# A change to a kernel

A Trainium2 kernel in raw Bass. Each change is traced through the code before it is run; then its result is given, and at the end why.

## The inputs

The reference program's inputs, by name, type and shape:

~~~text
L0_attn_hidden_states: float32 [2, 512, 512]
L0_attn_in_proj_w: float32 [18560, 512]
L0_attn_conv_w: float32 [10240, 1, 4]
L0_attn_conv_b: float32 [10240]
L0_attn_dt_bias: float32 [128]
L0_attn_A_log: float32 [128]
L0_attn_D: float32 [128]
L0_attn_norm_weight: float32 [8192]
L0_attn_out_proj_w: float32 [512, 8192]
L0_ffn_W: float32 [512, 512]
L0_ffn_b: float32 [512]
L0_ffn_A: float32 [64, 512]
L0_ffn_B: float32 [512, 64]
L0_ffn_gate_w: float32 [4, 512]
L0_ffn_gate_b: float32 [4]
~~~

## The kernel

This version passes the check below. Parts that the changes do not touch are left out, as marked.

~~~python
from contextlib import ExitStack
import numpy as np
import concourse.bass as bass
from concourse import mybir
F32 = mybir.dt.float32
F32R = mybir.dt.float32r
ALU = mybir.AluOpType
ACT = mybir.ActivationFunctionType
AXX = mybir.AxisListType.X
P = 128
NB, L, HID = 2, 512, 512
HEADS, HD, STATE, GROUPS, TAPS = 128, 64, 128, 8, 4
INTER = HEADS * HD
GN = GROUPS * STATE
KT = HID // P
NJ = L // P
NS = NJ - 1
STEPS = INTER // P
PER_GROUP = STEPS // GROUPS
EPS = 1e-5
RANKS = (8, 16, 32, 64)
MAXR = RANKS[-1]
NR = len(RANKS)
AG = MAXR + NR
UNITS = 2 * GROUPS + STEPS
LOADS = GROUPS + STEPS
NPAR = 7
SERIES = [1.0 / (2 * k + 1) for k in range(8)]
# ... lines 29 to 31 left out
PRO_DVE_VAR = 2 * NJ + 1
PRO_DVE_XN = PRO_DVE_VAR + NJ
PRO_DVE_XT = PRO_DVE_XN + NJ
PRO_DVE_ABS = PRO_DVE_XT + 2
PRO_DVE_AG = PRO_DVE_ABS + 2
PRO_DVE_SC = PRO_DVE_AG + 4
PRO_DVE_CS = PRO_DVE_SC + 15
PRO_DVE_DTT = PRO_DVE_CS + 1
PRO_DVE_UM = PRO_DVE_DTT + 16
PRO_DVE_DTD = PRO_DVE_UM + 1
PRO_DVE_UT = PRO_DVE_DTD + 1
PRO_DVE = PRO_DVE_UT + NJ
CONST, SCALED = 6, 3
CR = 4
def mixer_kernel(nc, x, w_step, w_bc, w_dt, w_out, par, headpar, w_ffn, w_ag, w_b, b_ffn, b_gate, out):
    with ExitStack() as ctx:
        def sb(name, shape, dt=F32):
            return ctx.enter_context(nc.sbuf_tensor(name, shape, dt))
        def sem(name):
            return ctx.enter_context(nc.semaphore(name))
        cs_dram = nc.dram_tensor("cs_rows", [NB, HEADS, L], F32, kind="Internal").ap()
        ec_dram = nc.dram_tensor("ec_rows", [NB, HEADS, L], F32, kind="Internal").ap()
        ident = sb("ident", [P, P])
        causal = sb("causal", [P, P])
        ones = sb("ones", [P, 1])
        chunked = sb("chunked", [P, L])
        par_sb = sb("par_sb", [P, UNITS, NPAR])
        hp = sb("hp", [P, 2])
        nA = sb("nA", [P, 2])
        w_b_sb = sb("w_b_sb", [MAXR, HID])
        b_row = sb("b_row", [P, HID])
        bg_row = sb("bg_row", [P, NR])
        minus_half = sb("minus_half", [P, NJ])
        xTh = sb("xTh", [P, NB, KT, L], F32R)
        xTl = sb("xTl", [P, NB, KT, L], F32R)
        gt = sb("gt", [P, GROUPS, L])
# ... lines 68 to 87 left out
        S = sb("S", [P, NS, P])
# ... lines 89 to 125 left out
        def bank(name):
            return ctx.enter_context(nc.psum_tensor(name, [P, L], F32))
        bo = [bank(f"bo{j}") for j in range(NJ)]
        bh, bg, bt, by = bank("bh"), bank("bg"), bank("bt"), bank("by")
        bank_b, bank_c = (bh, bt), (bg, by)
        ld_const, const_ok, scaled = sem("ld_const"), sem("const_ok"), sem("scaled")
        ld_x, ld_pw = [sem(f"ld_x{i}") for i in range(NB)], sem("ld_pw")
        ld_raw = [sem(f"ld_raw{i}") for i in range(2)]
        ld_rawo = [sem(f"ld_rawo{i}") for i in range(2)]
        ld_cs = [sem(f"ld_cs{i}") for i in range(2)]
        ld_ec = [sem(f"ld_ec{i}") for i in range(2)]
        st_cs, st_out = sem("st_cs"), sem("st_out")
        pv, pa, pp, pe_ = sem("pro_dve"), sem("pro_act"), sem("pro_pool"), sem("pro_pe")
        a_tap, a_th, a_tg, a_rl, a_ex, a_s1, a_xh, a_sq, a_wh, a_wn, a_woh, a_bt = (sem(n) for n in (
            "a_tap", "a_th", "a_tg", "a_rl", "a_ex", "a_s1", "a_xh", "a_sq", "a_wh", "a_wn", "a_woh", "a_bt"))
        p_wl, p_wol, p_xl, p_sqa, p_rr = (sem(n) for n in ("p_wl", "p_wol", "p_xl", "p_sqa", "p_rr"))
        v_tap, v_h2, v_x, v_xd, v_m, v_s, v_y1, v_off, v_add, v_xg, v_sg, v_g, v_ms, v_acc = (sem(n) for n in (
            "v_tap", "v_h2", "v_x", "v_xd", "v_m", "v_s", "v_y1", "v_off", "v_add", "v_xg", "v_sg", "v_g", "v_ms",
            "v_acc"))
        t_b, t_c, t_gm, t_bt, t_hs, t_g, t_t, t_st, t_d, t_off, t_out, t_ss = (sem(n) for n in (
            "t_b", "t_c", "t_gm", "t_bt", "t_hs", "t_g", "t_t", "t_st", "t_d", "t_off", "t_out", "t_ss"))
        def did(n, per=1, k=None):
            return n * per + (CR + (per if k is None else k))
        def landed(n):
            return 16 * (n // 2 + 1)
        def squares(b, m):
            return CR + (b * STEPS + m + 1) - (b * STEPS + m) // PER_GROUP - 1
        def start(eng, sems):
            for s in sems:
                eng.sem_inc(s, CR)
        def has(m):
            return 0 <= m < STEPS
        def chunk(c):
            return slice(P * c, P * (c + 1))
        block = ctx.enter_context(nc.Block())
        @block.sync
        def _(sp):
            def load_x(b):
                sp.dma_start(acc[:, b], x[b].rearrange("(j p) d -> p j d", p=P)).then_inc(ld_x[b], 16)
            load_x(0)
            sp.dma_start(par_sb[:, :, :], par).then_inc(ld_const, 16)
            sp.dma_start(hp[:, :], headpar).then_inc(ld_const, 16)
            sp.dma_start(w_b_sb[:, :], w_b).then_inc(ld_const, 16)
            sp.dma_start(b_row[:, :], b_ffn.unsqueeze(0).broadcast_to([P, HID])).then_inc(ld_const, 16)
            sp.dma_start(bg_row[:, :], b_gate.unsqueeze(0).broadcast_to([P, NR])).then_inc(ld_const, 16)
            def load_pair(n, src):
                sp.wait_ge(p_wl, did(n - 2))
                sp.dma_start(raw[:, n % 2, :], src).then_inc(ld_raw[n % 2], 16)
            for b in range(NB):
                sp.wait_ge(p_wol, did(b * STEPS - 1))
                sp.dma_start(raw_o[:, 0, :], w_dt).then_inc(ld_pw, 16)
                sp.dma_start(raw_o[:, 1, 0:KT * AG], w_ag).then_inc(ld_pw, 16)
                sp.wait_ge(t_d, did(b * STEPS - 1))
                sp.dma_start(raw_f, w_ffn).then_inc(ld_pw, 16)
                for g in range(GROUPS):
                    load_pair(b * LOADS + g, w_bc[g])
                    if b == 0 and g == 1:
                        load_x(1)
                sp.wait_ge(pv, b * PRO_DVE + PRO_DVE_CS)
                sp.dma_start(cs_dram[b], csT).then_inc(st_cs, 16)
                sp.wait_ge(pa, b * PRO_ACT + ACT_E)
                sp.dma_start(ec_dram[b], ecT).then_inc(st_cs, 16)
                sp.wait_ge(st_cs, b * 32 + 32)
                for m in range(-2, STEPS):
                    n = b * STEPS + m
                    if has(m + 2):
                        load_pair(b * LOADS + GROUPS + m + 2, w_step[m + 2])
                    if has(m):
                        sp.wait_ge(p_wol, did(n - 2))
                        sp.dma_start(raw_o[:, m % 2, :], w_out[m]).then_inc(ld_rawo[m % 2], 16)
                    if has(m + 1):
                        sp.wait_ge(a_ex, did(n - 1))
                        sp.dma_start(cs_row[:, (m + 1) % 2, :, :].rearrange("p h l -> p (h l)"),
                                     cs_dram[b:b + 1, 2 * m + 2:2 * m + 4, :].rearrange("a h l -> a (h l)")
                                     .broadcast_to([P, 2 * L])).then_inc(ld_cs[(m + 1) % 2], 16)
                    if has(m):
                        sp.wait_ge(v_off, did(n - 2))
                        for h in range(2):
                            sp.dma_start(ec_row[HD * h:HD * (h + 1), m % 2, :],
                                         ec_dram[b, 2 * m + h:2 * m + h + 1, P:L].broadcast_to([HD, NS * P])) \
                                .then_inc(ld_ec[m % 2], 16)
                sp.wait_ge(v_acc, did(b * GROUPS + (GROUPS - 1), NJ))
                sp.dma_start(out[b].rearrange("(j p) d -> p j d", p=P), acc[:, b, :, :]).then_inc(st_out, 16)
            sp.wait_ge(st_out, NB * 16)
        @block.scalar
        def _(act):
            start(act, (a_tap, a_th, a_tg, a_rl, a_ex, a_s1, a_xh, a_sq, a_wh, a_wn, a_woh, a_bt))
            act.wait_ge(ld_const, 80)
            act.activation(nA[:, 0:1], hp[:, 1:2], ACT.Exp).then_inc(scaled, 1)
            def split_hi(n):
                act.wait_ge(ld_raw[n % 2], landed(n))
                act.activation(wh[:, n % 2, :], raw[:, n % 2, :], ACT.Copy).then_inc(a_wh, 1)
            def last_tap(un, u, src):
                act.wait_ge(v_h2, did(un - 2))
                act.activation(cv[:, u, :], src[:, :], ACT.Identity, bias=par_sb[:, un % UNITS, TAPS:TAPS + 1],
                               scale=par_sb[:, un % UNITS, TAPS - 1:TAPS]).then_inc(a_tap, 1)
            def tanh_conv(un, u, dst):
                act.wait_ge(v_tap, did(un, 3))
                act.activation(dst[:, :], cv[:, u, :], ACT.Tanh, scale=0.5).then_inc(a_th, 1)
            def rises(b, m, h):
                for j in range(NJ):
                    e = act.activation(mt[:, m % 2, h, chunk(j)], cs_row[:, m % 2, h, chunk(j)], ACT.Relu,
                                       bias=cs_tok[:, b, j, 2 * m + h:2 * m + h + 1], scale=-1.0)
                e.then_inc(a_rl, 1)
            for b in range(NB):
                act.wait_ge(ld_pw, b * 48 + 48)
                act.wait_ge(t_out, did(b * STEPS - 1))
                act.activation(woh[:, 0, :], raw_o[:, 0, :], ACT.Copy).then_inc(pa, 1)
                act.activation(woh[:, 1, 0:KT * AG], raw_o[:, 1, 0:KT * AG], ACT.Copy).then_inc(pa, 1)
                act.activation(whf[b], raw_f, ACT.Copy).then_inc(pa, 1)
                for g in range(2):
                    split_hi(b * LOADS + g)
# ... lines 238 to 241 left out
                act.wait_ge(pv, b * PRO_DVE + PRO_DVE_ABS)
                act.activation(de, dab, ACT.Exp, scale=-1.0).then_inc(pa, 1)
                act.wait_ge(pv, b * PRO_DVE + PRO_DVE_SC)
                act.activation(ex[:, :, :], sc[:, :, :], ACT.Exp).then_inc(pa, 1)
# ... lines 246 to 251 left out
                for g in range(GROUPS + 1):
                    if g < GROUPS:
                        act.wait_ge(t_b, did(b * GROUPS + g))
                        last_tap(b * UNITS + 2 * g, 0, bank_b[g % 2])
                        act.wait_ge(t_c, did(b * GROUPS + g))
                        last_tap(b * UNITS + 2 * g + 1, 1, bank_c[g % 2])
                    if g < GROUPS:
                        split_hi(b * LOADS + g + 2)
                    if g < GROUPS:
                        tanh_conv(b * UNITS + 2 * g, 0, bank_b[g % 2])
                        tanh_conv(b * UNITS + 2 * g + 1, 1, bank_c[g % 2])
                    if g >= 1:
                        act.wait_ge(t_bt, did(b * GROUPS + g - 1))
                        act.activation(btok[:, g - 1], bo[3][:, 0:NS * P].rearrange("p (c k) -> p c k", c=NS),
                                       ACT.Copy).then_inc(a_bt, 1)
                    if g == 4:
                        act.wait_ge(pe_, b * PRO_PE + PE_CS)
                        act.activation(cs_tok[:, b], bo[0][:, :].rearrange("p (j h) -> p j h", j=NJ), ACT.Copy)
                        act.activation(dt_tok[:, b], bo[1][:, :].rearrange("p (j h) -> p j h", j=NJ), ACT.Copy) \
                            .then_inc(pa, 1)
                    if g == 5:
                        act.wait_ge(pe_, b * PRO_PE + PE_TABD)
                        act.activation(dd_tok[:, b], bo[0][:, 0:NS * P].rearrange("p (j h) -> p j h", j=NS), ACT.Copy)
                        act.activation(cd_bc[:, b], bo[1][:, 0:(NS - 1) * P].rearrange("p (j h) -> p j h", j=NS - 1),
                                       ACT.Copy).then_inc(pa, 1)
                for m in range(-2, STEPS + 2):
                    n, un, u = b * STEPS + m, b * UNITS + 2 * GROUPS + m, m % 2
                    if has(m - 2):
                        act.wait_ge(v_xg, did(n - 2))
                        act.wait_ge(t_out, did(n - 4))
                        act.activation(xh[:, u, :], xg[:, u, :], ACT.Copy).then_inc(a_xh, 1)
                        if (m - 2) % PER_GROUP == 0:
                            act.wait_ge(t_ss, did((n - 2) // PER_GROUP - 1))
                            act.activation(sqa[:, :], xg[:, u, :], ACT.Square).then_inc(a_sq, 1)
                        else:
                            act.wait_ge(p_sqa, squares(b, m - 3))
                            act.activation(sq[:, :], xg[:, u, :], ACT.Square).then_inc(a_sq, 1)
                    if has(m):
                        act.wait_ge(ld_cs[u], landed(n))
# ... lines 291 to 294 left out
                    if has(m - 1):
                        act.wait_ge(t_st, did(n - 1))
                        act.wait_ge(t_off, did(n - 2))
                        act.activation(S[:, 0, :], bt[:, 0:P], ACT.Copy).then_inc(a_s1, 1)
                    if has(m):
                        rises(b, m, 1)
                        tanh_conv(un, u, bh)
                        act.wait_ge(a_rl, did(n, 2))
                        act.activation(mt[:, u], mt[:, u], ACT.Exp, scale=-1.0).then_inc(a_ex, 1)
                    if has(m - 1):
                        act.wait_ge(ld_rawo[1 - u], landed(n - 1))
                        act.activation(raw_o[:, 1 - u, :], raw_o[:, 1 - u, :], ACT.Identity,
                                       scale=par_sb[:, 2 * GROUPS + m - 1, 6:7]).then_inc(a_wn, 1)
                    if has(m):
                        act.wait_ge(t_g, did(n))
                        act.wait_ge(v_sg, did(n - 1))
                        act.activation(tg[:, :], bg[:, :], ACT.Tanh, scale=0.5).then_inc(a_tg, 1)
                    if has(m - 1):
                        act.wait_ge(a_wn, did(n - 1))
                        act.wait_ge(t_out, did(n - 3))
                        act.activation(woh[:, 1 - u, :], raw_o[:, 1 - u, :], ACT.Copy).then_inc(a_woh, 1)
                    if m >= 0 and has(m + 2):
                        act.wait_ge(t_g, did(n))
                        split_hi(b * LOADS + GROUPS + m + 2)
        @block.gpsimd
        def _(pool):
            start(pool, (p_wl, p_wol, p_xl, p_sqa, p_rr))
            pool.memset(ident[:, :], 0.0).then_inc(const_ok, 1)
            pool.memset(causal[:, :], 0.25).then_inc(const_ok, 1)
            pool.memset(ones[:, :], 1.0).then_inc(const_ok, 1)
            pool.memset(minus_half[:, :], -0.5).then_inc(const_ok, 1)
            pool.memset(chunked[:, :], 1.0).then_inc(const_ok, 1)
            pool.wait_ge(const_ok, 5)
            pool.affine_select(out=ident[:, :], in_=ident[:, :], compare_op=ALU.not_equal, fill=1.0, base=0,
                               pattern=[[-1, P]], channel_multiplier=1)
            pool.affine_select(out=causal[:, :], in_=causal[:, :], compare_op=ALU.is_ge, fill=0.0, base=0,
                               pattern=[[1, P]], channel_multiplier=-1)
            pool.memset(chunked[:, :].rearrange("p (j c) -> p j c", j=NJ)[:, :, 0:1], 0.0).then_inc(const_ok, 1)
            def scale_consts():
                pool.wait_ge(scaled, 1)
                pool.tensor_scalar(nA[:, 1:2], nA[:, 0:1], -1.0, 1.0, ALU.mult, ALU.mult).then_inc(scaled, 1)
                pool.tensor_scalar(par_sb[:, :, 5:6], par_sb[:, :, 5:6], 0.5, 1.0, ALU.mult, ALU.mult) \
                    .then_inc(scaled, 1)
            def pieces(width):
                return [slice(c, c + 256) for c in range(0, width, 256)]
            def split_lo(n):
                pool.wait_ge(a_wh, did(n))
                for part in pieces(2 * KT * P):
                    e = pool.tensor_tensor(wl[:, n % 2, part], raw[:, n % 2, part], wh[:, n % 2, part].bitcast(F32),
                                           ALU.subtract)
                e.then_inc(p_wl, 1)
            def rms(g):
                pool.wait_ge(v_ms, did(g))
                pool.tensor_tensor(rr[:, :], ms[:, :], minus_half[:, :], ALU.pow).then_inc(p_rr, 1)
            for b in range(NB):
                pool.wait_ge(pv, b * PRO_DVE + PRO_DVE_VAR)
                pool.tensor_tensor(rstd[:, :], ve[:, :], minus_half[:, :], ALU.pow).then_inc(pp, 1)
                if b == 0:
                    pool.wait_ge(ld_const, 80)
                    scale_consts()
                pool.wait_ge(pa, b * PRO_ACT + ACT_FFN)
                pool.tensor_tensor(wol[:, 0, :], raw_o[:, 0, :], woh[:, 0, :].bitcast(F32), ALU.subtract) \
                    .then_inc(pp, 1)
                pool.tensor_tensor(wol[:, 1, 0:KT * AG], raw_o[:, 1, 0:KT * AG],
                                   woh[:, 1, 0:KT * AG].bitcast(F32), ALU.subtract).then_inc(pp, 1)
                pool.tensor_tensor(wlf[b], raw_f, whf[b].bitcast(F32), ALU.subtract).then_inc(pp, 1)
                for g in range(GROUPS):
                    split_lo(b * LOADS + g)
                    if g == 1:
                        pool.wait_ge(pv, b * PRO_DVE + PRO_DVE_XN)
                        for j in range(NJ):
                            e = pool.tensor_tensor(acc[:, b, j, :], acc[:, b, j, :], b_row[:, :], ALU.add)
                        e.then_inc(pp, 1)
                for m in range(-2, STEPS + 2):
                    n, u = b * STEPS + m, m % 2
                    if m - 2 >= PER_GROUP and (m - 2) % PER_GROUP == 0:
                        rms((n - 2) // PER_GROUP - 1)
                    if has(m - 2):
                        pool.wait_ge(a_xh, did(n - 2))
                        for part in pieces(L):
                            e = pool.tensor_tensor(xl[:, u, part], xg[:, u, part], xh[:, u, part].bitcast(F32),
                                                   ALU.subtract)
                        e.then_inc(p_xl, 1)
                        if (m - 2) % PER_GROUP:
                            pool.wait_ge(a_sq, did(n - 2))
                            pool.wait_ge(p_sqa, squares(b, m - 3))
                            for part in pieces(L):
                                e = pool.tensor_tensor(sqa[:, part], sqa[:, part], sq[:, part], ALU.add)
                            e.then_inc(p_sqa, 1)
                    if has(m - 1):
                        pool.wait_ge(a_woh, did(n - 1))
                        for part in pieces(HID):
                            e = pool.tensor_tensor(wol[:, 1 - u, part], raw_o[:, 1 - u, part],
                                                   woh[:, 1 - u, part].bitcast(F32), ALU.subtract)
                        e.then_inc(p_wol, 1)
                    if has(m + 2):
                        split_lo(b * LOADS + GROUPS + m + 2)
                rms(b * GROUPS + (GROUPS - 1))
        @block.tensor
        def _(pe):
            start(pe, (t_b, t_c, t_gm, t_bt, t_hs, t_g, t_t, t_st, t_d, t_off, t_out, t_ss))
            pe.wait_ge(const_ok, CONST)
            def three(dst, lhs, rhs, stop=True):
                pairs = [(lhs[a], rhs[c]) for a, c in ((0, 0), (0, 1), (1, 0))]
                for n, (a, c) in enumerate(pairs):
                    for k in range(KT):
                        mm = pe.matmul(dst, a(k), c(k), start=(n == 0 and k == 0),
                                       stop=(stop and n == 2 and k == KT - 1))
                return mm
            def weights(w, u, kind):
                return lambda k: w[:, u, (kind * KT + k) * P:(kind * KT + k + 1) * P]
            def tokens(t, b, j=None):
                return lambda k: t[:, b, k, :] if j is None else t[:, b, k, chunk(j)]
            def project(dst, b, u, kind):
                return three(dst[:, :], (weights(wh, u, kind), weights(wl, u, kind)), (tokens(xTh, b), tokens(xTl, b)))
            for b in range(NB):
                pe.wait_ge(v_acc, did(b * GROUPS - 1, NJ))
                pe.wait_ge(pv, b * PRO_DVE + PRO_DVE_XN)
                for j in range(NJ):
# ... lines 414 to 417 left out
                pe.wait_ge(pp, b * PRO_POOL + POOL_DT)
                pe.wait_ge(v_sg, did(b * STEPS - 1))
                three(bg[:, :], tuple((lambda k, w=w: w[:, 0, chunk(k)]) for w in (woh, wol)),
                      (tokens(xTh, b), tokens(xTl, b))).then_inc(pe_, 1)
                pe.wait_ge(pp, b * PRO_POOL + POOL_AG)
                pe.wait_ge(v_h2, did(b * UNITS - 1))
                for j in range(NJ):
                    mm = three(bh[:, AG * j:AG * (j + 1)], (tokens(xTh, b, j), tokens(xTl, b, j)),
# ... lines 426 to 432 left out
                for g in range(GROUPS + 1):
                    if g < GROUPS:
                        pe.wait_ge(p_wl, did(b * LOADS + g))
                        if g == 0:
                            pe.wait_ge(pv, b * PRO_DVE + PRO_DVE_AG)
                        elif g == 1:
                            pe.wait_ge(v_off, did(b * STEPS - 1))
                        else:
                            pe.wait_ge(v_h2, did(b * UNITS + 2 * g - 4))
                        project(bank_b[g % 2], b, g % 2, 0).then_inc(t_b, 1)
                        if g == 1:
                            pe.wait_ge(pv, b * PRO_DVE + PRO_DVE_UT)
                        elif g >= 2:
                            pe.wait_ge(v_h2, did(b * UNITS + 2 * g - 3))
                        project(bank_c[g % 2], b, g % 2, 1).then_inc(t_c, 1)
                    if g == 0:
                        pe.wait_ge(pv, b * PRO_DVE + PRO_DVE_UM)
                        pe.wait_ge(v_ms, did(b * GROUPS - 1))
                        for j in range(NJ):
                            mm = pe.transpose(by[0:MAXR, chunk(j)], um[:, j, :], ident[:, :])
# ... lines 453 to 462 left out
                    if g == 5:
                        pe.wait_ge(pa, b * PRO_ACT + ACT_TAB)
                        for c in range(NS):
                            pe.transpose(bo[0][:, chunk(c)], dtd[:, chunk(c)], ident[:, :])
                        for c in range(1, NS):
                            mm = pe.matmul(bo[1][:, chunk(c - 1)],
                                           ecT[:, P * c + P - 1:P * c + P].broadcast_to([P, P]),
                                           ident[:, :], start=True, stop=True)
                        mm.then_inc(pe_, 1)
                    if g >= 1:
                        n, u = b * GROUPS + g - 1, (g - 1) % 2
                        if g == 1:
                            pe.wait_ge(pv, b * PRO_DVE + PRO_DVE)
                        pe.wait_ge(v_h2, did(b * UNITS + 2 * g - 1))
                        pe.wait_ge(v_g, did(n - 1))
                        for j in range(NJ):
                            mm = pe.matmul(bo[2][:, chunk(j)], h2[:, u, chunk(j)], ct[:, g - 1, chunk(j)],
                                           start=True, stop=True)
                        mm.then_inc(t_gm, 1)
                        pe.wait_ge(a_bt, did(n - 1))
                        for c in range(NS):
                            mm = pe.transpose(bo[3][:, chunk(c)], h2[:, u, chunk(c)], ident[:, :])
                        mm.then_inc(t_bt, 1)
                for m in range(STEPS + 2):
                    n, un, u = b * STEPS + m, b * UNITS + 2 * GROUPS + m, m % 2
                    if has(m):
                        pe.wait_ge(p_wl, did(b * LOADS + GROUPS + m))
                        pe.wait_ge(v_h2, did(un - 1 if m else un - 4))
                        project(bh, b, u, 0).then_inc(t_hs, 1)
                    if has(m - 1):
                        g = (m - 1) % GROUPS
                        pe.wait_ge(v_xd, did(n - 1))
                        pe.wait_ge(v_x, did(n - 1))
                        if m == 1:
                            pe.wait_ge(a_bt, did(b * GROUPS + (GROUPS - 1)))
                        for c in range(NS):
                            mm = pe.matmul(bt[:, chunk(c)], btok[:, g, c, :], xd[:, c, :], start=True, stop=True)
                        mm.then_inc(t_st, 1)
                        pe.wait_ge(v_m, did(n - 1))
                        pe.wait_ge(v_xg, did(n - 2))
                        if m - 1 >= PER_GROUP and (m - 3) % PER_GROUP == PER_GROUP - 1:
                            pe.wait_ge(v_ms, did((n - 3) // PER_GROUP))
                        for j in range(NJ):
                            for h in range(2):
# ... lines 507 to 509 left out
                    if has(m):
                        pe.wait_ge(v_sg, did(n - 1))
                        if m == 0:
                            pe.wait_ge(v_h2, did(un - 3))
                        project(bg, b, u, 1).then_inc(t_g, 1)
                    if has(m - 1):
                        pe.wait_ge(v_s, did(n - 1, 4))
                        for c in range(NS):
                            mm = pe.matmul(bt[:, chunk(c)], S[:, c, :], ct[:, g, chunk(c + 1)], start=True, stop=True)
                        mm.then_inc(t_off, 1)
                    if has(m - 2):
                        first = (m - 2) % PER_GROUP == 0
                        pe.wait_ge(p_xl, did(n - 2))
                        pe.wait_ge(p_wol, did(n - 2))
                        if m == 2:
                            pe.wait_ge(a_bt, did(b * GROUPS + (GROUPS - 1)))
                            pe.wait_ge(v_g, did(b * GROUPS + (GROUPS - 1)))
                        for j in range(NJ):
                            if first and m > 2:
                                pe.wait_ge(v_acc, did((n - 2) // PER_GROUP - 1, NJ, j + 1))
                            for k, (a, c) in enumerate(((xh, woh), (xh, wol), (xl, woh))):
                                mm = pe.matmul(bo[j][:, :], a[:, u, chunk(j)], c[:, u, :], start=(first and k == 0),
                                               stop=False, skip_group_check=True)
                        mm.then_inc(t_out, 1)
                    if has(m):
                        pe.wait_ge(v_h2, did(un))
                        pe.wait_ge(v_off, did(n - 1))
                        for j in range(NJ):
                            mm = pe.transpose(bt[:, chunk(j)], h2[:, u, chunk(j)], ident[:, :])
                        mm.then_inc(t_t, 1)
                    if has(m - 2) and (m - 2) % PER_GROUP == PER_GROUP - 1:
                        pe.wait_ge(p_sqa, squares(b, m - 2))
                        pe.wait_ge(v_xg, did(min(n - 1, b * STEPS + STEPS - 1)))
                        for j in range(NJ):
                            mm = pe.matmul(by[:, j:j + 1], sqa[:, chunk(j)], ones[:, 0:1], start=True, stop=True)
                        mm.then_inc(t_ss, 1)
        @block.vector
        def _(dve):
            start(dve, (v_tap, v_h2, v_x, v_xd, v_m, v_s, v_y1, v_off, v_add, v_xg, v_sg, v_g, v_ms, v_acc))
            def tap(un, u, src, k):
                if k == 1:
                    dve.wait_ge(a_tap, did(un))
                else:
                    dve.wait_ge(v_tap, did(un, 3, k - 1))
                dve.scalar_tensor_tensor(out=cv[:, u, k:], in0=src[:, 0:L - k],
                                         scalar=par_sb[:, un % UNITS, TAPS - 1 - k:TAPS - k], in1=cv[:, u, k:],
                                         op0=ALU.mult, op1=ALU.add).then_inc(v_tap, 1)
            def silu_conv(un, u, src, dst):
                dve.wait_ge(a_th, did(un))
                dve.scalar_tensor_tensor(out=dst, in0=src[:, :], scalar=1.0, in1=cv[:, u, :],
                                         op0=ALU.add, op1=ALU.mult).then_inc(v_h2, 1)
            def mean_square(g):
                dve.wait_ge(t_ss, did(g))
                dve.tensor_scalar(ms[:, :], by[:, 0:NJ], 1.0 / (INTER // GROUPS), 4 * EPS, ALU.mult, ALU.add) \
                    .then_inc(v_ms, 1)
            def add_group(b, g):
                dve.wait_ge(p_rr, did(g))
                dve.wait_ge(t_out, did(g * PER_GROUP + (PER_GROUP - 1)))
                for j in range(NJ):
                    dve.scalar_tensor_tensor(out=acc[:, b, j, :], in0=bo[j][:, :], scalar=rr[:, j:j + 1],
                                             in1=acc[:, b, j, :], op0=ALU.mult, op1=ALU.add).then_inc(v_acc, 1)
            def next_state(b, i, c):
                for h in range(2):
                    cols = slice(HD * h, HD * (h + 1))
                    dve.scalar_tensor_tensor(out=S[:, c, cols], in0=S[:, c - 1, cols],
                                             scalar=cd_bc[:, b, c - 1, 2 * i + h:2 * i + h + 1],
                                             in1=bt[:, P * c + HD * h:P * c + HD * (h + 1)],
                                             op0=ALU.mult, op1=ALU.add).then_inc(v_s, 1)
            def prologue(b):
                done = [0]
                def tick(ins):
                    done[0] += 1
                    ins.then_inc(pv, 1)
                def link(ins):
                    tick(ins)
                    dve.wait_ge(pv, b * PRO_DVE + done[0])
# ... lines 586 to 594 left out
                dve.wait_ge(pp, b * PRO_POOL + POOL_RSTD)
                dve.wait_ge(v_m, did(b * STEPS - 1))
                for j in range(NJ):
                    link(dve.tensor_scalar(xn[:, j, :], acc[:, b, j, :], mv[:, j, 0:1], rstd[:, j:j + 1],
# ... lines 599 to 604 left out
                assert done[0] == PRO_DVE_XT
                dve.wait_ge(const_ok, CONST)
                dve.wait_ge(scaled, SCALED)
                dve.wait_ge(pe_, b * PRO_PE + PE_DT)
                dve.wait_ge(a_ex, did(b * STEPS - 1))
                dve.wait_ge(a_sq, did(b * STEPS - 1))
                dve.wait_ge(p_xl, did(b * STEPS - 1))
                dve.wait_ge(t_ss, did(b * GROUPS - 1))
                link(dve.tensor_scalar(dv, bg[:, :], hp[:, 0:1], None, ALU.add))
# ... lines 614 to 667 left out
            for b in range(NB):
                prologue(b)
                for g in range(GROUPS + 1):
                    un = b * UNITS + 2 * g
                    if g < GROUPS:
                        for k in range(1, TAPS):
                            tap(un, 0, bank_b[g % 2], k)
                        for k in range(1, TAPS):
                            tap(un + 1, 1, bank_c[g % 2], k)
                    if g == 1:
                        dve.wait_ge(pe_, b * PRO_PE + PE_LORA)
                        dve.wait_ge(pp, b * PRO_POOL + POOL_ACC)
                        for j in range(NJ):
                            dve.tensor_tensor(acc[:, b, j, :], bo[j][:, :], acc[:, b, j, :], ALU.add).then_inc(pv, 1)
                    if g < GROUPS:
                        silu_conv(un, 0, bank_b[g % 2], h2[:, g % 2, :])
                        silu_conv(un + 1, 1, bank_c[g % 2], ct[:, g, :])
                    if g >= 1:
                        dve.wait_ge(t_gm, did(b * GROUPS + g - 1))
                        dve.tensor_tensor(gt[:, g - 1, :].rearrange("p (j c) -> p j c", j=NJ),
                                          bo[2][:, :].rearrange("p (j c) -> p j c", j=NJ),
                                          causal[:, :].unsqueeze(1).broadcast_to([P, NJ, P]), ALU.mult) \
                            .then_inc(v_g, 1)
                for m in range(STEPS + 2):
                    n, un, u = b * STEPS + m, b * UNITS + 2 * GROUPS + m, m % 2
                    ended = (n - 2) // PER_GROUP - 1 if m - 2 >= PER_GROUP and (m - 2) % PER_GROUP == 0 else None
                    if ended is not None:
                        mean_square(ended)
                    heads = slice(2 * m - 2, 2 * m)
                    if has(m - 1):
                        dve.wait_ge(t_t, did(n - 1))
                        dve.wait_ge(t_st, did(n - 2))
                        if m == 1:
                            dve.wait_ge(pa, b * PRO_ACT + ACT_TABD)
                        dve.tensor_tensor(xd[:, :, :].rearrange("p j (h c) -> p j h c", h=2),
                                          bt[:, 0:NS * P].rearrange("p (j h c) -> p j h c", j=NS, h=2),
                                          dd_tok[:, b, :, heads].unsqueeze(3).broadcast_to([P, NS, 2, HD]),
                                          ALU.mult).then_inc(v_xd, 1)
                        dve.wait_ge(t_d, did(n - 2))
                        dve.tensor_tensor(xt[:, :, :].rearrange("p j (h c) -> p j h c", h=2),
                                          bt[:, :].rearrange("p (j h c) -> p j h c", j=NJ, h=2),
                                          dt_tok[:, b, :, heads].unsqueeze(3).broadcast_to([P, NJ, 2, HD]),
                                          ALU.mult).then_inc(v_x, 1)
                    if has(m):
                        tap(un, u, bh, 1)
                    if has(m - 1):
                        dve.wait_ge(a_s1, did(n - 1))
                        next_state(b, m - 1, 1)
                    if has(m):
                        tap(un, u, bh, 2)
                        tap(un, u, bh, 3)
                    if has(m - 1):
                        dve.wait_ge(v_s, did(n - 1, 4, 2))
                        next_state(b, m - 1, 2)
                        dve.wait_ge(t_d, did(n - 1))
                        dve.scalar_tensor_tensor(out=by[:, :], in0=h2[:, 1 - u, :],
                                                 scalar=par_sb[:, 2 * GROUPS + m - 1, 5:6], in1=by[:, :],
                                                 op0=ALU.mult, op1=ALU.add).then_inc(v_y1, 1)
                    if ended is not None:
                        add_group(b, ended)
                    if has(m):
                        dve.wait_ge(t_t, did(n - 2))
                        silu_conv(un, u, bh, h2[:, u, :])
                        dve.wait_ge(a_tg, did(n))
                        dve.scalar_tensor_tensor(out=sg[:, u, :], in0=tg[:, :], scalar=1.0, in1=bg[:, :],
                                                 op0=ALU.add, op1=ALU.mult).then_inc(v_sg, 1)
                    if has(m - 1):
                        dve.wait_ge(t_off, did(n - 1))
                        dve.wait_ge(ld_ec[1 - u], 2 * landed(n - 1))
                        dve.tensor_tensor(yo[:, :], bt[:, 0:NS * P], ec_row[:, 1 - u, :], ALU.mult).then_inc(v_off, 1)
                        dve.wait_ge(v_off, did(n - 1))
                        dve.wait_ge(v_y1, did(n - 1))
                        dve.tensor_tensor(by[:, P:], by[:, P:], yo[:, :], ALU.add).then_inc(v_add, 1)
                        dve.wait_ge(v_add, did(n - 1))
                        dve.wait_ge(p_xl, did(n - 3))
                        dve.wait_ge(a_sq, did(n - 3))
                        dve.tensor_tensor(xg[:, 1 - u, :], by[:, :], sg[:, 1 - u, :], ALU.mult).then_inc(v_xg, 1)
                    if has(m):
                        dve.wait_ge(a_ex, did(n))
                        dve.wait_ge(v_g, did(b * GROUPS + min(m, GROUPS - 1)))
                        dve.tensor_tensor(mt[:, u], mt[:, u],
                                          gt[:, m % GROUPS, :].unsqueeze(1).broadcast_to([P, 2, L]),
                                          ALU.mult).then_inc(v_m, 1)
                mean_square(b * GROUPS + (GROUPS - 1))
                add_group(b, b * GROUPS + (GROUPS - 1))
_HEADS = [h for i in range(STEPS) for h in (16 * (i // 8) + i % 8, 16 * (i // 8) + i % 8 + 8)]
_INS = ["x", "w_step", "w_bc", "w_dt", "w_out", "par", "headpar", "w_ffn", "w_ag", "w_b", "b_ffn", "b_gate"]
def kernel(**inputs):
    import concourse.bacc as bacc
    from concourse.bass_utils import run_bass_kernel_spmd as run
    np_ = {k.split("_", 1)[1]: np.asarray(v) for k, v in inputs.items()}
    at = {k: np_[k] for k in np_}
# ... lines 760 to 762 left out
    def by_d(rows):
        return rows.reshape(-1, P, KT, P).transpose(0, 3, 2, 1)
# ... lines 765 to 786 left out
    for name in _INS:
        a = np.ascontiguousarray(given[name])
        arrays[f"in_{name}"] = a
        args.append(nc.dram_tensor(f"in_{name}", a.shape, F32, kind="ExternalInput").ap())
    out = nc.dram_tensor("out_dram", (NB, L, HID), F32, kind="ExternalOutput").ap()
# ... lines 792 to 795 left out
~~~

## The check

Each version is built for the chip and then run in the instruction-level simulator with its race detector on. The run must end, and the outputs must be finite and agree with the reference within bounds. A version can fail by a data race, a semaphore race, a deadlock, NaN or inf, wrong values, a read of memory that it has not written, or a refusal by the build. The simulator fills memory that was never written with NaN and refuses most reads of bytes that still belong to an earlier tile.

## Change 1, to the kernel above

~~~diff
--- before.py
+++ after.py
@@ -41,7 +41,7 @@
 PRO_DVE_DTD = PRO_DVE_UM + 1
 PRO_DVE_UT = PRO_DVE_DTD + 1
 PRO_DVE = PRO_DVE_UT + NJ
-CONST, SCALED = 6, 3
+CONST, SCALED = 5, 3
 CR = 4
 def mixer_kernel(nc, x, w_step, w_bc, w_dt, w_out, par, headpar, w_ffn, w_ag, w_b, b_ffn, b_gate, out):
     with ExitStack() as ctx:
@@ -52,7 +52,6 @@
         cs_dram = nc.dram_tensor("cs_rows", [NB, HEADS, L], F32, kind="Internal").ap()
         ec_dram = nc.dram_tensor("ec_rows", [NB, HEADS, L], F32, kind="Internal").ap()
         ident = sb("ident", [P, P])
-        causal = sb("causal", [P, P])
         ones = sb("ones", [P, 1])
         chunked = sb("chunked", [P, L])
         par_sb = sb("par_sb", [P, UNITS, NPAR])
@@ -138,9 +137,10 @@
         pv, pa, pp, pe_ = sem("pro_dve"), sem("pro_act"), sem("pro_pool"), sem("pro_pe")
         a_tap, a_th, a_tg, a_rl, a_ex, a_s1, a_xh, a_sq, a_wh, a_wn, a_woh, a_bt = (sem(n) for n in (
             "a_tap", "a_th", "a_tg", "a_rl", "a_ex", "a_s1", "a_xh", "a_sq", "a_wh", "a_wn", "a_woh", "a_bt"))
-        p_wl, p_wol, p_xl, p_sqa, p_rr = (sem(n) for n in ("p_wl", "p_wol", "p_xl", "p_sqa", "p_rr"))
-        v_tap, v_h2, v_x, v_xd, v_m, v_s, v_y1, v_off, v_add, v_xg, v_sg, v_g, v_ms, v_acc = (sem(n) for n in (
-            "v_tap", "v_h2", "v_x", "v_xd", "v_m", "v_s", "v_y1", "v_off", "v_add", "v_xg", "v_sg", "v_g", "v_ms",
+        a_g = sem("a_g")
+        p_g, p_wl, p_wol, p_xl, p_sqa, p_rr = (sem(n) for n in ("p_g", "p_wl", "p_wol", "p_xl", "p_sqa", "p_rr"))
+        v_tap, v_h2, v_x, v_xd, v_m, v_s, v_y1, v_off, v_add, v_xg, v_sg, v_ms, v_acc = (sem(n) for n in (
+            "v_tap", "v_h2", "v_x", "v_xd", "v_m", "v_s", "v_y1", "v_off", "v_add", "v_xg", "v_sg", "v_ms",
             "v_acc"))
         t_b, t_c, t_gm, t_bt, t_hs, t_g, t_t, t_st, t_d, t_off, t_out, t_ss = (sem(n) for n in (
             "t_b", "t_c", "t_gm", "t_bt", "t_hs", "t_g", "t_t", "t_st", "t_d", "t_off", "t_out", "t_ss"))
@@ -209,7 +209,7 @@
             sp.wait_ge(st_out, NB * 16)
         @block.scalar
         def _(act):
-            start(act, (a_tap, a_th, a_tg, a_rl, a_ex, a_s1, a_xh, a_sq, a_wh, a_wn, a_woh, a_bt))
+            start(act, (a_g, a_tap, a_th, a_tg, a_rl, a_ex, a_s1, a_xh, a_sq, a_wh, a_wn, a_woh, a_bt))
             act.wait_ge(ld_const, 80)
             act.activation(nA[:, 0:1], hp[:, 1:2], ACT.Exp).then_inc(scaled, 1)
             def split_hi(n):
@@ -261,6 +261,8 @@
                         tanh_conv(b * UNITS + 2 * g, 0, bank_b[g % 2])
                         tanh_conv(b * UNITS + 2 * g + 1, 1, bank_c[g % 2])
                     if g >= 1:
+                        act.wait_ge(t_gm, did(b * GROUPS + g - 1))
+                        act.activation(gt[:, g - 1, :], bo[2][:, :], ACT.Copy, scale=0.25).then_inc(a_g, 1)
                         act.wait_ge(t_bt, did(b * GROUPS + g - 1))
                         act.activation(btok[:, g - 1], bo[3][:, 0:NS * P].rearrange("p (c k) -> p c k", c=NS),
                                        ACT.Copy).then_inc(a_bt, 1)
@@ -318,17 +320,14 @@
                         split_hi(b * LOADS + GROUPS + m + 2)
         @block.gpsimd
         def _(pool):
-            start(pool, (p_wl, p_wol, p_xl, p_sqa, p_rr))
+            start(pool, (p_g, p_wl, p_wol, p_xl, p_sqa, p_rr))
             pool.memset(ident[:, :], 0.0).then_inc(const_ok, 1)
-            pool.memset(causal[:, :], 0.25).then_inc(const_ok, 1)
             pool.memset(ones[:, :], 1.0).then_inc(const_ok, 1)
             pool.memset(minus_half[:, :], -0.5).then_inc(const_ok, 1)
             pool.memset(chunked[:, :], 1.0).then_inc(const_ok, 1)
-            pool.wait_ge(const_ok, 5)
+            pool.wait_ge(const_ok, 4)
             pool.affine_select(out=ident[:, :], in_=ident[:, :], compare_op=ALU.not_equal, fill=1.0, base=0,
                                pattern=[[-1, P]], channel_multiplier=1)
-            pool.affine_select(out=causal[:, :], in_=causal[:, :], compare_op=ALU.is_ge, fill=0.0, base=0,
-                               pattern=[[1, P]], channel_multiplier=-1)
             pool.memset(chunked[:, :].rearrange("p (j c) -> p j c", j=NJ)[:, :, 0:1], 0.0).then_inc(const_ok, 1)
             def scale_consts():
                 pool.wait_ge(scaled, 1)
@@ -358,8 +357,14 @@
                 pool.tensor_tensor(wol[:, 1, 0:KT * AG], raw_o[:, 1, 0:KT * AG],
                                    woh[:, 1, 0:KT * AG].bitcast(F32), ALU.subtract).then_inc(pp, 1)
                 pool.tensor_tensor(wlf[b], raw_f, whf[b].bitcast(F32), ALU.subtract).then_inc(pp, 1)
-                for g in range(GROUPS):
-                    split_lo(b * LOADS + g)
+                for g in range(GROUPS + 1):
+                    if g < GROUPS:
+                        split_lo(b * LOADS + g)
+                    if g >= 1:
+                        pool.wait_ge(a_g, did(b * GROUPS + g - 1))
+                        scores = gt[:, g - 1, :].rearrange("p (j c) -> p j c", j=NJ)
+                        pool.affine_select(out=scores, in_=scores, compare_op=ALU.is_ge, fill=0.0, base=0,
+                                           pattern=[[0, NJ], [1, P]], channel_multiplier=-1).then_inc(p_g, 1)
                     if g == 1:
                         pool.wait_ge(pv, b * PRO_DVE + PRO_DVE_XN)
                         for j in range(NJ):
@@ -474,7 +479,7 @@
                         if g == 1:
                             pe.wait_ge(pv, b * PRO_DVE + PRO_DVE)
                         pe.wait_ge(v_h2, did(b * UNITS + 2 * g - 1))
-                        pe.wait_ge(v_g, did(n - 1))
+                        pe.wait_ge(a_g, did(n - 1))
                         for j in range(NJ):
                             mm = pe.matmul(bo[2][:, chunk(j)], h2[:, u, chunk(j)], ct[:, g - 1, chunk(j)],
                                            start=True, stop=True)
@@ -523,7 +528,7 @@
                         pe.wait_ge(p_wol, did(n - 2))
                         if m == 2:
                             pe.wait_ge(a_bt, did(b * GROUPS + (GROUPS - 1)))
-                            pe.wait_ge(v_g, did(b * GROUPS + (GROUPS - 1)))
+                            pe.wait_ge(a_g, did(b * GROUPS + (GROUPS - 1)))
                         for j in range(NJ):
                             if first and m > 2:
                                 pe.wait_ge(v_acc, did((n - 2) // PER_GROUP - 1, NJ, j + 1))
@@ -545,7 +550,7 @@
                         mm.then_inc(t_ss, 1)
         @block.vector
         def _(dve):
-            start(dve, (v_tap, v_h2, v_x, v_xd, v_m, v_s, v_y1, v_off, v_add, v_xg, v_sg, v_g, v_ms, v_acc))
+            start(dve, (v_tap, v_h2, v_x, v_xd, v_m, v_s, v_y1, v_off, v_add, v_xg, v_sg, v_ms, v_acc))
             def tap(un, u, src, k):
                 if k == 1:
                     dve.wait_ge(a_tap, did(un))
@@ -682,12 +687,6 @@
                     if g < GROUPS:
                         silu_conv(un, 0, bank_b[g % 2], h2[:, g % 2, :])
                         silu_conv(un + 1, 1, bank_c[g % 2], ct[:, g, :])
-                    if g >= 1:
-                        dve.wait_ge(t_gm, did(b * GROUPS + g - 1))
-                        dve.tensor_tensor(gt[:, g - 1, :].rearrange("p (j c) -> p j c", j=NJ),
-                                          bo[2][:, :].rearrange("p (j c) -> p j c", j=NJ),
-                                          causal[:, :].unsqueeze(1).broadcast_to([P, NJ, P]), ALU.mult) \
-                            .then_inc(v_g, 1)
                 for m in range(STEPS + 2):
                     n, un, u = b * STEPS + m, b * UNITS + 2 * GROUPS + m, m % 2
                     ended = (n - 2) // PER_GROUP - 1 if m - 2 >= PER_GROUP and (m - 2) % PER_GROUP == 0 else None
@@ -744,7 +743,7 @@
                         dve.tensor_tensor(xg[:, 1 - u, :], by[:, :], sg[:, 1 - u, :], ALU.mult).then_inc(v_xg, 1)
                     if has(m):
                         dve.wait_ge(a_ex, did(n))
-                        dve.wait_ge(v_g, did(b * GROUPS + min(m, GROUPS - 1)))
+                        dve.wait_ge(p_g, did(b * GROUPS + min(m, GROUPS - 1)))
                         dve.tensor_tensor(mt[:, u], mt[:, u],
                                           gt[:, m % GROUPS, :].unsqueeze(1).broadcast_to([P, 2, L]),
                                           ALU.mult).then_inc(v_m, 1)
~~~

### Trace

1. The diff in order.
- `CONST` goes from 6 to 5, and the SBUF tensor `causal` is dropped.
- Semaphores `a_g` and `p_g` are new; `v_g` is gone. The `start` lists of ACT, Pool and DVE follow.
- ACT, prologue group loop, `g >= 1`: waits on `t_gm`, copies `bo[2]` times 0.25 into `gt[:, g - 1, :]`, increments `a_g`.
- Pool constants: the `causal` memset and select go, and the internal wait goes from 5 to 4.
- Pool group loop: now `range(GROUPS + 1)`. For `g >= 1` it waits on `a_g`, runs `affine_select` in place on `gt`, and increments `p_g`. This stands before the `if g == 1` block that updates `acc`.
- PE: two waits on `v_g` become waits on `a_g` (reuse of `bo[2]`).
- DVE: the product of `bo[2]` and `causal` goes, with its `t_gm` wait. The wait before the `mt` product becomes `p_g`.

2. Constants. Increments of `const_ok`: ident, ones, minus_half and chunked memsets give 4, and the later chunked memset gives 5. `pool.wait_ge(const_ok, 4)` needs exactly the first four, and PE and DVE wait for 5. Does 5 cover the select on `ident`, which has no increment? The Trainium skill's PSUM page calls the GpSimd queue strict FIFO, and its GPSIMD page has each core take its share in order, with completion only when all eight are done. So the memset that gives 5 completes after the select. The count is consistent.

3. Semaphore starts. `start` adds CR = 4 to each. `did(n)` = n + 5. For b = 0, g = 1: `did(0)` = 5 on `a_g`, met by ACT's first increment, 4 + 1. For the last, b = 1, g = 8: `did(15)` = 20 = 4 + 16. `p_g` has the same numbers. PE at its first scores waits `a_g` for `did(-1)` = 4, which the start gives. No other line increments either semaphore.

4. Operands. ACT reads PSUM `bo[2]`, 512 fp32 values in one bank, and writes SBUF; both are legal. Pool touches only `gt` in SBUF. The pattern `[[0, NJ], [1, P]]` with multiplier -1 gives c - p per chunk and keeps c >= p. That is the mask the old `causal` held, with its pattern `[[1, P]]` and multiplier -1, and the value 0.25 now comes from the scale. The same values result.

5. Is `gt` rewritten in b = 1 while DVE still reads it for b = 0? ACT writes after `t_gm` of group 8, and PE issues that only after `pe.wait_ge(pv, b * PRO_DVE + PRO_DVE)`. The DVE prologue of b = 1 has `dve.wait_ge(v_m, did(b * STEPS - 1))`, so all b = 0 products with `gt` have finished by then. Closed.

6. `bo[2]` reuse. PE's scores for group n wait `a_g` at `did(n - 1)`, so ACT's read is over. At m = 2, `a_g` at `did(b * GROUPS + 7)` covers the last read before `bo[2]` becomes an output bank. For b = 0, DVE at g = 1 also reads `bo[2]` as the `acc` addend, and PE's wait for the full `PRO_DVE` comes before the first scores overwrite it. That last wait deserves a closer look, since it also decides when `t_gm` can rise.

7. Question: can Pool get past its first wait on `a_g`? Run b = 0, g = 1. Pool issues `split_lo(1)`, then `pool.wait_ge(a_g, did(0))`, needing 5. Only afterwards comes
`if g == 1: pool.wait_ge(pv, ... PRO_DVE_XN)`, the four adds of `b_row` into `acc`, and `e.then_inc(pp, 1)`.

8. Who raises `a_g` to 5? ACT at g = 1. Before it stand `last_tap` for units 2 and 3, `split_hi(3)` and two `tanh_conv`. `split_hi(3)` needs load 3, which waits `p_wl` at `did(1)`, given by `split_lo(1)`. The taps need DVE's taps at g = 1, which stand ahead of DVE's g = 1 `acc` block. ACT therefore reaches `act.wait_ge(t_gm, did(0))`, needing 5.

9. Who raises `t_gm` to 5? PE at g = 1, after
`if g == 1: pe.wait_ge(pv, b * PRO_DVE + PRO_DVE)`.
`PRO_DVE = PRO_DVE_UT + NJ`. The last four increments of `pv` in a batch are those of DVE at g = 1: `dve.tensor_tensor(acc[:, b, j, :], bo[j][:, :], acc[:, b, j, :], ALU.add).then_inc(pv, 1)`, four trips. Part of the prologue is left out, but could it give the full count alone? Then four more per batch would carry `pv` past `b * PRO_DVE`, and `link`, which waits for exactly `b * PRO_DVE + done[0]`, would be off in b = 1. The name and the size NJ both fit the four adds.

10. What does DVE wait for ahead of those adds? `dve.wait_ge(pp, b * PRO_POOL + POOL_ACC)`. The value of `POOL_ACC` is in left out lines. Pool's increments of `pp` per batch, counted from the code: `rstd` 1, `wol` 0 and 1 make 3, `wlf` 4, `acc` 5. DVE reads the `acc` that Pool rewrites with `b_row`, and no other wait there orders it behind Pool, so the constant must be 5 for the base version to be race-free. The fifth increment is the one behind Pool's wait on `a_g`.

11. The ring at b = 0, g = 1:
- Pool waits `a_g` >= 5, held by ACT.
- ACT waits `t_gm` >= 5, held by PE.
- PE waits `pv` >= `PRO_DVE`, held by DVE's four `acc` adds.
- DVE waits `pp` >= 5, held by Pool's increment, which follows its `a_g` wait.
Each queue is in program order and none has another path. In the version before, Pool's `acc` block followed `split_lo(1)` directly and DVE's masking product came after its own `acc` adds, so nothing fed back into Pool.

12. Correction check on step 8: even if ACT stopped earlier, it could not raise `a_g`, so the ring only tightens. Does anything else increment `a_g` or `pp`? `start` gives `a_g` 4 only, and `pp` gets nothing outside Pool.

13. Remaining place: DVE's wait `p_g` at `did(b * GROUPS + min(m, 7))` covers `gt[:, m]` for the first eight trips, and all groups afterwards. For m = 0 it needs 5, the first select. The select itself waits `a_g`, so the in-place read is ordered. Sound, though never reached.

14. Weighing: the mask, counts, bank reuse and `gt` reuse across batches hold. The four-engine ring does not depend on timing, and stands in the first batch ahead of any output. No access in the printed lines before it is newly unordered. The forecast is that all four engines stop at g = 1 of batch 0, and the run never ends.

Verdict before the run: it deadlocks (chance of passing: 3 in 100).

### Result

The version deadlocked.

~~~text
DeadlockException: Deadlock detected!
simulate(): machine quiescent with 31 timeline(s) still parked — deadlock:
  core 0 I-1333: parked on SemWait { wait: SyncWait { sync_type: semaphore, id: 154, ant_name: Some("t_gm"), wait_mode: sem_ge_imm, wait_value: Some(5), wait_reg: None }, receive_overhead_ns: 8 }
  core 0 I-17953: parked on SemWait { wait: SyncWait { sync_type: semaphore, id: 118, ant_name: Some("pro_pool"), wait_mode: sem_ge_imm, wait_value: Some(5), wait_reg: None }, receive_overhead_ns: 7 }
[cut]
~~~

## Trying a fix

Step 11 found this ring. In the message, cut after two waits, `t_gm` at 5 fits ACT's wait and `pro_pool` at 5 DVE's. A repair must let Pool give its fifth `pp` increment before waiting on `a_g`; moving the `acc` block ahead keeps the masking on Pool.

~~~diff
--- before.py
+++ after.py
@@ -361,4 +361,9 @@
                     if g < GROUPS:
                         split_lo(b * LOADS + g)
+                    if g == 1:
+                        pool.wait_ge(pv, b * PRO_DVE + PRO_DVE_XN)
+                        for j in range(NJ):
+                            e = pool.tensor_tensor(acc[:, b, j, :], acc[:, b, j, :], b_row[:, :], ALU.add)
+                        e.then_inc(pp, 1)
                     if g >= 1:
                         pool.wait_ge(a_g, did(b * GROUPS + g - 1))
@@ -366,9 +371,4 @@
                         pool.affine_select(out=scores, in_=scores, compare_op=ALU.is_ge, fill=0.0, base=0,
                                            pattern=[[0, NJ], [1, P]], channel_multiplier=-1).then_inc(p_g, 1)
-                    if g == 1:
-                        pool.wait_ge(pv, b * PRO_DVE + PRO_DVE_XN)
-                        for j in range(NJ):
-                            e = pool.tensor_tensor(acc[:, b, j, :], acc[:, b, j, :], b_row[:, :], ALU.add)
-                        e.then_inc(pp, 1)
                 for m in range(-2, STEPS + 2):
                     n, u = b * STEPS + m, m % 2
~~~

Pool's `acc` adds now wait only for `PRO_DVE_XN`, so DVE, PE and ACT can reach `a_g`. Counts and space stay the same. Later trips give `split_lo(g)` before the wait, which is what PE and ACT need. DVE no longer waits on `t_gm`, but ACT's `t_gm` and `t_bt` waits precede the next `tanh_conv`, so reuse of `h2` stays ordered. A fault in the first run's unreached part remains the small risk. Chance of passing: 90 in 100.

The patched version passed the check.

The run confirms that this order lets all engines finish and that the results agree; it does not test the patch on a chip. The patch cures the ring: the select at `g == 1` now queues behind the `acc` adds, an order that the waits through `a_g`, `t_gm`, `pv` and `pp` already demanded, and the masking stays on Pool. "Must" is too strict: handing the masking back to DVE, as in the first kernel, would open the ring too. "Now wait only for `PRO_DVE_XN`" leaves out queue order: the adds also follow `split_lo(1)` and its wait on `a_wh`.

## Why change 1 failed

The rule is queue order: an engine takes its stream in order, so an increment behind a wait that is never met never happens. Before the change, no wait ahead of Pool's fifth `pp` increment in a batch depended on DVE's `acc` adds of that batch, so those adds could not block the increment that they need. A chip would hang too, since the Trainium skill's hang guide names unsatisfiable semaphore waits as a cause; not run.

The trace in hindsight. The forecast was right. Step 7 decided it by setting the new `a_g` wait before the `acc` block, and step 11 closed the ring. Step 8 misplaces one wait: `tanh_conv` is what waits for DVE's taps at g = 1, while `last_tap` waits on `v_h2` of the group before; its conclusion stands. Step 11's "nothing fed back into Pool" holds only up to the fifth `pp` increment: in the first kernel `split_lo(4)` needs ACT's `split_hi(4)`, which stands behind ACT's first `t_bt` wait and so behind DVE's `acc` adds.

Step 9 inferred from the counts that `link` needs, a name and a size that DVE's four adds complete `PRO_DVE`, because part of the prologue is left out. Step 10 derived `POOL_ACC` as 5 from the printed `pp` increments, its definition being left out. The message's `pro_pool` value bears out step 10, though it names no engine. The results support step 9 without printing the `pv` wait: moving only the `acc` block ahead of the select ended the deadlock.

Step 13 called the `p_g` wait sound though never reached. The patched version reaches it and passes.

To carry over. When a change puts a new wait into an engine's stream, list every increment that engine still owes after that wait. Then follow the awaited semaphore back through each producer's earlier waits, to see whether one of them needs an owed increment.
